# A change to a kernel

A Trainium2 kernel in Tile for eight cores. Each change is traced through the code before it is run; then its result is given, and at the end why.

## The inputs

From the reference program:

~~~python
kernel_name = 'mk_adaln_d1_jaxref_r4_500914'
~~~

The reference program's inputs, by name, type and shape, before any split over the cores:

~~~text
L0_attn_x: bfloat16 [4, 1024, 256]
L0_attn_norm_w: bfloat16 [256]
L0_attn_norm_b: bfloat16 [256]
L0_attn_in_proj_w: bfloat16 [256, 1024]
L0_attn_conv_w: bfloat16 [512, 4]
L0_attn_conv_b: bfloat16 [512]
L0_attn_x_proj_w: bfloat16 [512, 160]
L0_attn_dt_proj_w: bfloat16 [128, 512]
L0_attn_dt_proj_b: bfloat16 [512]
L0_attn_A_log: bfloat16 [512, 16]
L0_attn_D_param: bfloat16 [512]
L0_attn_out_proj_w: bfloat16 [512, 256]
L0_ffn_Wp1: bfloat16 [256, 128]
L0_ffn_bp1: bfloat16 [128]
L0_ffn_Wp2: bfloat16 [128, 8]
L0_ffn_bp2: bfloat16 [8]
L0_ffn_W1: bfloat16 [8, 256, 512]
L0_ffn_b1: bfloat16 [8, 512]
L0_ffn_W2: bfloat16 [8, 512, 256]
L0_ffn_b2: bfloat16 [8, 256]
L0_ffn_Wo: bfloat16 [256, 256]
L0_ffn_bo: bfloat16 [256]
L0_c: bfloat16 [4, 256]
L0_wmod: bfloat16 [256, 1536]
~~~

## The kernel

This version passes the check below. Parts that the changes do not touch are left out, as marked.

~~~python
import concourse.bass as bass
import concourse.tile as tile
from concourse import mybir
from concourse.libnrt import (
    PhysicalAddress,
    get_dma_mask_from_physical,
    logical_to_physical_core_id,
)
BF = mybir.dt.bfloat16
F32 = mybir.dt.float32
U32 = mybir.dt.uint32
ALU = mybir.AluOpType
AF = mybir.ActivationFunctionType
ET = mybir.EngineType
L = 1024
NS = 16
def input_shard_spec():
    ab = ("core_a", "core_b")
    return {
        "L0_attn_x": (ab, None, None),
        "L0_c": (ab, None),
        "L0_attn_dt_proj_w": (None, "hbm"),
        "L0_attn_dt_proj_b": ("hbm",),
        "L0_attn_A_log": ("hbm", None),
        "L0_attn_D_param": ("hbm",),
    }
def _peer(arm, rank):
    lg = arm.logical - arm.logical % 8 + rank
    phys = logical_to_physical_core_id(lg % 128, arm.node_id_4, trn_type="TRN2")
    pa = PhysicalAddress.from_phys(phys, node_id=arm.node_id_4)
    mask = get_dma_mask_from_physical(arm.pa.phys, phys)
    return pa, mask
def kernel(tc, ins, outs):
    nc = tc.nc
    out = outs[0]
    I = {k[3:]: v[tuple(slice(None) for _ in v.shape)] for k, v in ins.items()}
    pid = nc.partition_id()
    j = pid % 2
    from contextlib import ExitStack
    es = ExitStack()
    with es:
        cst = es.enter_context(tc.sbuf_pool(name="cst", bufs=1))
        dram = es.enter_context(
            tc.tile_pool(name="dram", bufs=1, space=bass.MemoryType.DRAM)
        )
        def T(shape, dt, name, pool=None):
            return (pool or cst).tile(shape, dt, name=name)
        yr = [T([128, 528], BF, "yr%d" % t) for t in range(2)]
        CH = ((0, 1), (1, 2), (2, 3), (3, 4))
        every = [T([128, 7, b - a, 256], BF, "every%d" % a) for a, b in CH]
        xrv = [T([128, 512], BF, "xrv%d" % g) for g in range(2)]
        brv = [T([32, 512], BF, "brv%d" % g) for g in range(2)]
        xsn = [T([128, 512], BF, "xsn%d" % g) for g in range(2)]
        bsn = [T([32, 512], BF, "bsn%d" % g) for g in range(2)]
        cc = es.enter_context(
            tc.collective(
                replica_groups=[list(range(8))],
                shared_outs=[yr[0][:], yr[1][:]]
                + [a[:] for a in every]
                + [a[:] for a in xrv]
# ... lines 61 to 67 left out
        sem_b = cc.sems[8:10]
        scp = es.enter_context(tc.sbuf_pool(name="scanc", bufs=1))
        sp = es.enter_context(tc.sbuf_pool(name="scan", bufs=3))
        head = tc.sbuf_pool(name="head", bufs=1)
        hp = head.__enter__()
# ... lines 73 to 79 left out
        for a, b in ((0, 2), (2, 4)):
            nc.sync.dma_start(out=x_all[:, a:b, :], in_=xsrc[:, a:b, :])
        wmod = T([128, 2, 1536], BF, "wmod", hp)
        wmv = I["wmod"].rearrange("(k p) n -> p k n", p=128)
        nc.sync.dma_start(out=x_all[:, 4:8, :], in_=xsrc[:, 4:8, :])
        nc.scalar.dma_start(out=wmod[:, :, 0:512], in_=wmv[:, :, 0:512])
        in_w = T([128, 2, 256], BF, "in_w", hp)
# ... lines 87 to 90 left out
        HO = ((0, j * 256), (1, 256 - j * 256))
# ... lines 92 to 100 left out
        ident = T([128, 128], BF, "ident")
# ... lines 102 to 183 left out
        onec = T([128, 1], F32, "onec")
        nc.vector.memset(onec[:], 1.0)
        onesm = T([128, 128], F32, "onesm")
        nc.gpsimd.memset(onesm[:], 1.0 / 256.0)
        hnT = T([128, 2, 4 + L], BF, "hnT", hp)
        nc.vector.memset(hnT[:, :, 0:4], 0.0)
        csr = T([128, 2, 128], BF, "csr", hp)
        a1 = T([128, 256], BF, "a1", hp)
# ... lines 192 to 198 left out
        a2T = T([128, 2], F32, "a2T")
        negA = T([128, 2, NS], F32, "negA")
        st = T([128, 8, 6], F32, "st", hp)
        mv = T([128, 8, 2], F32, "mv", hp)
# ... lines 203 to 208 left out
        h_all = T([128, 8, 256], BF, "h_all", hp)
        hn = T([128, 8, 256], BF, "hn", hp)
        Wf = T([128, 4, 2, 256], BF, "Wf", hp)
        nwf = T([128, 2], F32, "nwf", hp)
        nbf = T([128, 2], F32, "nbf", hp)
        cbf = T([128, 2], F32, "cbf", hp)
        dtbf = T([128, 2], F32, "dtbf")
        dparf = T([128, 2], F32, "dparf", hp)
        u = T([128, 2, L], BF, "u")
        sres = T([128, 2, L], BF, "sres")
        BCT = T([32, L], BF, "BCT", hp)
        Bl = T([128, 8, NS], BF, "Bl")
        Blf = T([128, 8, 3], F32, "Blf")
        cdram = dram.tile([16, L], BF, name="cdram")
        delta = T([128, 2, L], BF, "delta")
        duT = T([128, 8, 256], BF, "duT")
        crep = T([128, NS, L], BF, "crep", scp)
        diagB = T([128, NS, 8, 128], BF, "diagB", scp)
        diagD = T([128, 2, 128], BF, "diagD")
        V = nc.vector
        def mod_mm(c0, n):
            pm = psw.tile([128, 512], F32, name="w")
            for k in range(2):
                nc.tensor.matmul(
                    pm[:, 0:n],
                    csr[:, k, :],
                    wmod[:, k, c0 : c0 + n],
                    start=(k == 0),
                    stop=(k == 1),
                )
            return pm
        def warmup(n):
            warm = psh.tile([128, 512], F32, name="pa", bufs=2)
            for _ in range(n):
                nc.tensor.matmul(
                    warm[:], csr[:, 0, :], wmod[:, 0, 0:512], start=True, stop=True
                )
        def bn_head(src, st, t):
            V.bn_stats(out=st[:, t, :], in_=src[:, t, :])
        def ag_head(st, mv, ts):
            for t in ts:
                V.bn_aggr(out=mv[:, t, :], in_=st[:, t, :])
        def rstd_head(mv, rs, g):
            gs = slice(4 * g, 4 * g + 4)
            nc.scalar.activation(rs[:, gs], mv[:, gs, 1], AF.Ln, bias=epsc[:])
            nc.scalar.activation(rs[:, gs], rs[:, gs], AF.Exp, scale=-0.5)
        def nmr_head(mv, rs, nm, g):
            gs = slice(4 * g, 4 * g + 4)
            V.scalar_tensor_tensor(
                nm[:, gs], mv[:, gs, 0], -1.0, rs[:, gs], op0=ALU.mult, op1=ALU.mult
            )
        def ts_on(eng, dst, src, mv, rs, t):
            eng.tensor_scalar(
                dst[:, t, :],
                src[:, t, :],
                mv[:, t, 0:1],
                rs[:, t : t + 1],
                op0=ALU.subtract,
                op1=ALU.mult,
            )
        def ts_act(dst, src, nm, rs, t):
            nc.scalar.activation(
                dst[:, t, :], src[:, t, :], AF.Identity,
                bias=nm[:, t : t + 1], scale=rs[:, t : t + 1],
            )
        def modul(g):
            hv = h_all[:, 4 * g : 4 * g + 4, :]
            V.tensor_tensor(
                hv, hv, a1[:].unsqueeze(1).to_broadcast([128, 4, 256]), op=ALU.mult
            )
            V.tensor_tensor(
                hv, hv, sa[:].unsqueeze(1).to_broadcast([128, 4, 256]), op=ALU.add
            )
        def conv_fold(t, k):
            osl = slice(128 * t, 128 * t + 128)
            cwt = cwr[:, 512 * t : 512 * t + 512].rearrange("p (o k) -> p k o", k=4)
            nc.gpsimd.tensor_tensor(
                Wf[:, :, k, osl],
                in_w[:, k, osl].unsqueeze(1).to_broadcast([128, 4, 128]),
                cwt,
                op=ALU.mult,
            )
        def GS(g):
            return slice(512 * g, 512 * g + 512)
        def transposes(g):
            for k in range(2):
                pt = psw.tile([128, 512], BF, name="w")
# ... lines 296 to 306 left out
                else:
                    V.tensor_scalar(
                        o, pt[:], nwf[:, k : k + 1], nbf[:, k : k + 1],
                        op0=ALU.mult, op1=ALU.add,
                    )
        def in_proj(g, t):
            px = psh.tile([128, 512], F32, name="pa" if t == 0 else "pb", bufs=2)
            for k in range(2):
                for tap in range(4):
                    o = 1 + tap + 512 * g
                    nc.tensor.matmul(
                        px[:],
                        Wf[:, tap, k, 128 * t : 128 * t + 128],
                        hnT[:, k, o : o + 512],
                        start=(k == 0 and tap == 0),
                        stop=(k == 1 and tap == 3),
                    )
            nc.scalar.activation(u[:, t, GS(g)], px[:], AF.Silu, bias=cbf[:, t : t + 1])
        def res_mm(g, t):
            px = psh.tile([128, 512], F32, name="pa", bufs=2)
            for k in range(2):
                nc.tensor.matmul(
                    px[:],
                    in_wr[:, k, 128 * t : 128 * t + 128],
                    hnT[:, k, 4 + 512 * g : 516 + 512 * g],
                    start=(k == 0),
                    stop=(k == 1),
                )
            return px
        def res_evac(g, t, px):
            nc.scalar.copy(out=sres[:, t, GS(g)], in_=px[:])
        pdc = {}
        def x_proj(g):
            pd = psh.tile([128, 512], F32, name="pd", bufs=1)
            for t in range(2):
                nc.tensor.matmul(
                    pd[:], xw[:, t, 0:128], u[:, t, GS(g)], start=(t == 0), stop=(t == 1)
                )
            V.tensor_copy(out=xsn[g][:], in_=pd[:])
            pc = psh.tile([32, 512], F32, name="pc", bufs=1)
            for t in range(2):
                nc.tensor.matmul(
                    pc[:], xw[:, t, 128:160], u[:, t, GS(g)], start=(t == 0), stop=(t == 1)
                )
            nc.scalar.copy(out=bsn[g][:], in_=pc[:])
            for arm in tc.SwitchCoreId([ET.Pool]):
                r = arm.logical % 8
                pa, mask = _peer(arm, r ^ 1)
                for dst, src, sem in ((xrv[g], xsn[g], sem_x[g]), (brv[g], bsn[g], sem_b[g])):
                    cc.remote_dma(
                        dst[:], src[:], remote_sem=sem, pid=pa.pnc,
                        routing_id=pa.rid, dma_engine_mask=mask,
                    )
                cc.wait_inc(sem_x[g], bin(mask).count("1"), acquire=[xrv[g][:]])
                cc.wait_inc(sem_b[g], bin(mask).count("1"), acquire=[brv[g][:]])
            pdc[g] = (pd, pc)
        def x_sum(g):
            V.tensor_tensor(xrv[g][:], pdc[g][0][:], xrv[g][:], op=ALU.add)
        def bc_sum(g):
            V.tensor_tensor(BCT[:, GS(g)], pdc[g][1][:], brv[g][:], op=ALU.add)
            nc.sync.dma_start(out=cdram[:, GS(g)], in_=BCT[16:32, GS(g)])
        def b_tr(g):
            pbl = psw.tile([128, 4, 32], BF, name="w")
            for b in range(4):
                nc.tensor.transpose(
                    pbl[:, b, :],
                    BCT[:, 512 * g + 128 * b : 512 * g + 128 * b + 128],
                    ident[0:32, 0:32],
                )
            return pbl
        def b_evac(g, pbl):
            V.tensor_copy(out=Bl[:, 4 * g : 4 * g + 4, :], in_=pbl[:, :, 0:16])
        def dt_mm(t, g, pool, name):
            pz = pool.tile([128, 512], F32, name=name, bufs=2)
            nc.tensor.matmul(
                pz[:], dtw[:, 128 * t : 128 * t + 128], xrv[g][:], start=True, stop=True
            )
            return pz
        def dt_act(t, g, pz):
            nc.scalar.activation(
                delta[:, t, GS(g)], pz[:], AF.Softplus, bias=dtbf[:, t : t + 1]
            )
        def du_mul(t, g):
            du = sp.tile([128, 512], BF, name="mm", bufs=5)
            V.tensor_tensor(du[:], delta[:, t, GS(g)], u[:, t, GS(g)], op=ALU.mult)
            return du
        def du_tr(du):
            pt = psw.tile([128, 512], BF, name="w")
            for b in range(4):
                nc.tensor.transpose(
                    pt[:, 128 * b : 128 * b + 128],
                    du[:, 128 * b : 128 * b + 128],
                    ident[:],
                )
            return pt
        def du_evac(t, g, pt):
            o = duT[:, 4 * g : 4 * g + 4, 128 * t : 128 * t + 128]
            i_ = pt[:].rearrange("p (b d) -> p b d", b=4)
            if t == 0:
                V.tensor_copy(out=o, in_=i_)
            else:
                nc.scalar.copy(out=o, in_=i_)
        def diag(n, g):
            nc.gpsimd.affine_select(
                out=diagB[:, n, 4 * g : 4 * g + 4, :],
                in_=Bl[:, 4 * g : 4 * g + 4, n : n + 1].to_broadcast([128, 4, 128]),
                compare_op=ALU.is_equal,
                fill=0.0,
                base=0,
                pattern=[[0, 4], [-1, 128]],
                channel_multiplier=1,
            )
        owg = T([128, 4, 256], BF, "owg")
# ... lines 420 to 437 left out
        def pre2():
            nc.scalar.copy(out=wp1f[:], in_=wp1[:])
            nc.scalar.copy(out=wp2f[:], in_=wp2[:])
            nc.scalar.copy(out=bp1f[:], in_=bp1[:])
            nc.scalar.copy(out=bp2f[:], in_=bp2[:])
            for k in range(2):
                nc.scalar.activation(
                    wp1a[:, k, :], wp1[:, k, :], AF.Identity, scale=a2T[:, k : k + 1]
                )
        def pre2b():
            pcm = psw.tile([128, 128], F32, name="w")
            for k in range(2):
                nc.tensor.matmul(
                    pcm[:], onesm[:], wp1a[:, k, :], start=(k == 0), stop=(k == 1)
                )
            pb1 = psw.tile([128, 1], F32, name="w")
            for k in range(2):
                nc.tensor.matmul(
                    pb1[:], wp1f[:, k, :], sbT[:, k : k + 1], start=(k == 0), stop=(k == 1)
                )
            return pcm, pb1
        def pre2c(pcm, pb1):
            nc.vector.tensor_tensor(
                wp1a[:], wp1a[:], pcm[:].unsqueeze(1).to_broadcast([128, 2, 128]),
                op=ALU.subtract,
            )
            nc.vector.tensor_tensor(bp1f[:], bp1f[:], pb1[:], op=ALU.add)
        def pre3():
            ptb = psw.tile([128, 6, 8], BF, name="w")
            for f in range(4):
                nc.tensor.transpose(
                    ptb[:, f, :], b1r[:, 128 * f : 128 * f + 128], ident[0:8, 0:8]
                )
            for f in range(2):
                nc.tensor.transpose(
                    ptb[:, 4 + f, :], b2r[:, 128 * f : 128 * f + 128], ident[0:8, 0:8]
                )
            return ptb
        def pre3b(ptb):
            nc.scalar.copy(out=b1T[:].rearrange("p e f -> p f e"), in_=ptb[:, 0:4, :])
            nc.scalar.copy(out=b2T[:].rearrange("p e f -> p f e"), in_=ptb[:, 4:6, :])
        def gate_vec(g_, gtmp):
            V.tensor_scalar(gtmp, g_, 0.0, 2.0, op0=ALU.is_ge, op1=ALU.mult)
            V.scalar_tensor_tensor(g_, g_, -1.0, g_, op0=ALU.mult, op1=ALU.max)
            V.tensor_scalar(g_, g_, 0.25, None, op0=ALU.max)
            V.scalar_tensor_tensor(g_, gtmp, -1.0, g_, op0=ALU.add, op1=ALU.mult)
# ... lines 484 to 498 left out
        nc.scalar.copy(out=sa[:], in_=pm[:, 0:256])
# ... lines 500 to 514 left out
        nc.scalar.copy(out=ga[:], in_=pm[:, 0:256])
        nc.scalar.copy(out=bgs[:], in_=pm[:, 256:512])
# ... lines 517 to 519 left out
        nc.scalar.copy(out=gb[:], in_=pm[:, 256:512])
        pcol = psw.tile([128, 2, 2], F32, name="w")
# ... lines 522 to 533 left out
        V.tensor_copy(out=nwf[:], in_=nw[:])
        V.tensor_copy(out=nbf[:], in_=nb[:])
# ... lines 536 to 539 left out
        V.tensor_copy(out=sbT[:], in_=pcol[:, 0, :])
# ... lines 541 to 549 left out
        V.tensor_copy(out=cbf[:], in_=cb[:])
        V.tensor_copy(out=dtbf[:], in_=dtb[:])
        V.tensor_copy(out=dparf[:], in_=dpar[:])
        for t in range(2):
            V.tensor_scalar(
                diagD[:, t, :], ident[:], dparf[:, t : t + 1], None, op0=ALU.mult
            )
        for t in range(4, 8):
            ts_on(V, hn, h_all, mv2, rs2, t)
        in_proj(0, 0)
        in_proj(0, 1)
        transposes(1)
        in_proj(1, 0)
        gate_vec(ga[:], gtmp[:])
        gab = ga[:].unsqueeze(1).to_broadcast([128, 4, 256])
        V.tensor_tensor(owg[:], ow[:], gab, op=ALU.mult)
        x_proj(0)
# ... lines 567 to 575 left out
        V.scalar_tensor_tensor(gb[:], gb[:], -1.0, gb[:], op0=ALU.mult, op1=ALU.max)
        V.tensor_scalar(gb[:], gb[:], 0.25, None, op0=ALU.max)
        for n in range(5):
            diag(n, 0)
# ... lines 580 to 582 left out
        r01 = res_mm(0, 1)
        res_evac(0, 1, r01)
        x_sum(1)
        bc_sum(1)
        dt_act(0, 1, dt_mm(0, 1, psh, "pb"))
        nc.scalar.preload_act_table_set("exp_and_others")
        for n in range(NS):
            nc.sync.dma_start(
                out=crep[:, n, :], in_=cdram[n : n + 1, :].to_broadcast([128, L])
            )
        du0 = du_mul(0, 0)
        r10 = res_mm(1, 0)
        pbl = b_tr(1)
        pt0 = du_tr(du0)
        du1 = du_mul(0, 1)
        b_evac(1, pbl)
        V.tensor_copy(out=Blf[:], in_=Bl[:, :, 13:16])
        r11 = res_mm(1, 1)
        du_evac(0, 0, pt0)
        pt1 = du_tr(du1)
        du_evac(0, 1, pt1)
        V.scalar_tensor_tensor(gb[:], gtmp[:], -1.0, gb[:], op0=ALU.add, op1=ALU.mult)
        for n in range(3):
            diag(n, 1)
        dA_first = sp.tile([128, L], F32, name="dA", bufs=4)
        nc.scalar.activation(dA_first[:], delta[:, 0, :], AF.Exp, scale=negA[:, 0, 0:1])
        res_evac(1, 0, r10)
        res_evac(1, 1, r11)
        ms_cm.__exit__(None, None, None)
        psh_cm.__exit__(None, None, None)
        head.__exit__(None, None, None)
        late = es.enter_context(tc.sbuf_pool(name="late", bufs=1, reuse_waits="tile"))
        psy_cm = tc.psum_pool(name="psy", bufs=1, reuse_waits="tile")
        psy = psy_cm.__enter__()
        psb_cm = tc.psum_pool(name="psb", bufs=2, reuse_waits="tile")
        psb = psb_cm.__enter__()
        w1 = T([128, 8, 2, 512], BF, "w1", late)
        nc.sync.dma_start(
            out=w1[:], in_=I["ffn_W1"].rearrange("e (k p) f -> p e k f", p=128)
        )
        w2 = T([128, 8, 4, 256], BF, "w2", late)
        nc.sync.dma_start(
            out=w2[:], in_=I["ffn_W2"].rearrange("e (k p) f -> p e k f", p=128)
        )
        ygo = [T([128, 512], BF, "ygo%d" % t) for t in range(2)]
        ygs = [T([128, 528], BF, "ygs%d" % t) for t in range(2)]
        def lhs(dt, sl):
            return ygo[dt][:, sl] if dt < 2 else yr[dt - 2][:, sl]
        def lhs_last(dt):
            return (ygs[dt] if dt < 2 else yr[dt - 2])[:, 527:528]
        def po_acc(dt, last=False, tiles=range(4)):
            for i in tiles:
                nc.tensor.matmul(
                    po[i // 2][:, i % 2, :],
                    lhs(dt, slice(128 * i, 128 * i + 128)),
                    owg[:, dt, :],
                    start=False,
                    stop=last and i % 2 == 1,
                )
        def po_init():
            for h in range(2):
                p = psw.tile([128, 2, 256], F32, name="w")
                po.append(p)
                for i in range(2):
                    nc.tensor.matmul(
                        p[:, i, :], ident[:], x_all[:, bass.ds(j * 4 + (2 * h + i), 1), :],
                        start=(i == 0), stop=False
                    )
                    nc.tensor.matmul(
                        p[:, i, :], ident[:], gah[:, 2 * h + i, :], start=False, stop=False
                    )
        def exchange(t):
            for arm in tc.SwitchCoreId([ET.Pool]):
                r = arm.logical % 8
                pa, mask = _peer(arm, r ^ 1)
                cc.remote_dma(
                    yr[t][:], ygs[t][:], remote_sem=sem_y[t], pid=pa.pnc,
                    routing_id=pa.rid, dma_engine_mask=mask,
                )
                cc.wait_inc(sem_y[t], bin(mask).count("1"), acquire=[yr[t][:]])
        ms_cm = tc.manual_schedule(
            engines={ET.Pool, ET.PE, ET.DVE, ET.Activation}
        )
        ms_cm.__enter__()
        LAG = 4
        DVE_N = (2, 4, 7, 11, 31)
        pys = [None, None]
        mms = {}
        def acc(s):
            t, n = divmod(s, NS)
            if n == 0:
                py = psy.tile([128, L], F32, name="py")
                pys[t] = py
                for g in range(2):
                    nc.tensor.matmul(
                        py[:, GS(g)], diagD[:, t, :], u[:, t, GS(g)], start=True, stop=False
                    )
            py = pys[t]
            for g in range(2):
                nc.tensor.matmul(
                    py[:, GS(g)], ident[:], mms[s][:, GS(g)],
                    start=False, stop=(n == NS - 1),
                )
        def gate(t, py):
            nc.vector.tensor_tensor(
                ygs[t][:, 0:512],
                py[:, bass.ds(512 - j * 512, 512)],
                sres[:, t, bass.ds(512 - j * 512, 512)],
                op=ALU.mult,
            )
            nc.vector.tensor_tensor(
                ygs[t][:, 512:528], py[:, 1008:1024], sres[:, t, 1008:1024], op=ALU.mult
            )
            nc.vector.tensor_tensor(
                ygo[t][:],
                py[:, bass.ds(j * 512, 512)],
                sres[:, t, bass.ds(j * 512, 512)],
                op=ALU.mult,
            )
        K = {}
        def diag_act(n, g):
            for b in range(4 * g, 4 * g + 4):
                nc.scalar.activation(
                    diagB[:, n, b, :], ident[:], AF.Copy, scale=Blf[:, b, n - 13 : n - 12]
                )
        def hooks(s):
            if 8 <= s < 14:
                diag_act(13 + (s - 8) // 2, s % 2)
            if s == 1:
                K["z"] = [dt_mm(1, g, psw, "w") for g in range(2)]
            if s == 2:
                nc.scalar.activation(gb3[:], gb[:], AF.Identity, scale=0.3)
            if s == 3:
                for g in range(2):
                    dt_act(1, g, K["z"][g])
            if s == 5:
                K["t0"] = du_tr(du_mul(1, 0))
            if s == 6:
                K["t1"] = du_tr(du_mul(1, 1))
            if s == 7:
                for t in range(2):
                    nc.scalar.activation(sres[:, t, :], sres[:, t, :], AF.Silu)
            if s == 9:
                du_evac(1, 0, K["t0"])
            if s == 10:
                du_evac(1, 1, K["t1"])
            if s == 16:
                K["tb"] = pre3()
            if s == 17:
                pre2()
            if s == 21:
                K["p"] = pre2b()
            if s == 22:
                pre2c(*K["p"])
            if s == 24:
                pbo = psw.tile([128, 256], F32, name="w")
                nc.tensor.matmul(pbo[:], one1[:], bo[:], start=True, stop=True)
                K["bo"] = pbo
            if s == 27:
                nc.scalar.copy(out=bob[:], in_=K["bo"][:])
            if s == 19:
                pre3b(K["tb"])
            if s == 16 + LAG:
                yb = sp.tile([128, L], BF, name="mm", bufs=5)
                nc.scalar.copy(out=yb[:], in_=pys[0][:])
                gate(0, yb)
            if s == 24 + LAG:
                po_init()
            if s == 25 + LAG:
                po_acc(0)
            if s == 26 + LAG:
                po_acc(2)
        for s in range(2 * NS):
            t, n = divmod(s, NS)
            if s == 0:
                dA = dA_first
            else:
                dA = sp.tile([128, L], F32, name="dA", bufs=4)
                nc.scalar.activation(
                    dA[:], delta[:, t, :], AF.Exp, scale=negA[:, t, n : n + 1]
                )
            last_dA = dA
            pbu = psb.tile([128, L], F32, name="pbu")
            if s >= 26:
                nc.tensor.matmul(
                    pbu[:, 0:512], ident[:], u[:, 0, 0:512], start=True, stop=True
                )
            for blk in range(8):
                nc.tensor.matmul(
                    pbu[:, 128 * blk : 128 * blk + 128],
                    duT[:, blk, 128 * t : 128 * t + 128],
                    diagB[:, n, blk, :],
                    start=True,
                    stop=True,
                )
            if s == 16 + LAG:
                hooks(s)
            if s >= LAG:
                acc(s - LAG)
            if s != 16 + LAG:
                hooks(s)
            hh = sp.tile([128, L], BF, name="hh", bufs=4)
            nc.vector.tensor_tensor_scan(
                out=hh[:],
                data0=dA[:],
                data1=pbu[:],
                initial=0.0,
                op0=ALU.mult,
                op1=ALU.add,
            )
            mm = sp.tile([128, L], BF, name="mm", bufs=5)
            mms[s] = mm
            eng = nc.vector if s in DVE_N else nc.gpsimd
            if s == 2 * NS - 1:
                for g in range(2):
                    V.tensor_tensor(
                        mm[:, GS(g)], hh[:, GS(g)], crep[:, n, GS(g)], op=ALU.mult
                    )
            else:
                eng.tensor_tensor(mm[:], hh[:], crep[:, n, :], op=ALU.mult)
            if t == 0 and n + 3 < 13:
                diag(n + 3, 1)
            if t == 0 and n + 5 < 13:
                diag(n + 5, 0)
            if s == 18 + LAG:
                exchange(0)
        for s in range(2 * NS - LAG, 2 * NS):
            if s == 2 * NS - 2:
                idle = psb.tile([128, L], F32, name="pbu")
                for _ in range(6):
                    nc.tensor.matmul(
                        idle[:, 0:512], ident[:], u[:, 0, 0:512], start=True, stop=True
                    )
            acc(s)
        nc.gpsimd.tensor_tensor(bgs[:], gb[:], bgs[:], op=ALU.mult)
        nc.gpsimd.tensor_tensor(bob[:], bob[:], gb3[:], op=ALU.mult)
        nc.gpsimd.tensor_tensor(gba2[:], gb[:], gba2[:], op=ALU.mult)
        gate(1, pys[1])
        exchange(1)
        ms_cm.__exit__(None, None, None)
        psb_cm.__exit__(None, None, None)
        psy_cm.__exit__(None, None, None)
        ps2 = es.enter_context(tc.psum_pool(name="ps2", bufs=1, reuse_waits="tile"))
        dumg = T([1, 1], F32, "dumg", late)
        nc.scalar.activation(dumg[:], last_dA[0:1, 0:1], AF.Gelu)
        mt_cm = tc.manual_schedule(
# ... lines 829 to 831 left out
        V = nc.vector
        xs_ = T([128, 2, 2], F32, "xs_", late)
        ms = T([128, 2], F32, "ms", late)
        vr = T([128, 1], F32, "vr", late)
        gr = T([128, 1], F32, "gr", late)
        mx = T([1, 8], F32, "mx", late)
        ix = T([1, 8], U32, "ix", late)
        nt = T([128, 4, 256], BF, "nt", late)
        st3 = T([128, 4, 6], F32, "st3", late)
        mv3 = T([128, 4, 2], F32, "mv3", late)
        rs3 = T([128, 4], F32, "rs3", late)
        nm3 = T([128, 4], F32, "nm3", late)
        rT = [T([128, 512], BF, "rT%d" % q, late) for q in range(2)]
        fin = [T([128, b - a, 256], BF, "fin%d" % a, late) for a, b in CH]
        h2T = [
            sp.tile([128, 2, 128 * (b - a)], BF, name="mm", bufs=5) for a, b in CH
        ]
        aT = [
            sp.tile([128, 4, 128 * (b - a)], BF, name="dA", bufs=4) for a, b in CH
        ]
        def warm2(n):
            w = ps2.tile([128, 512], F32, name="pF", bufs=3)
            for _ in range(n):
                nc.tensor.matmul(w[:], ident[:], u[:, 0, 0:512], start=True, stop=True)
        po_acc(1)
        plc = ps2.tile([128, 2], F32, name="pR")
        def plc_part(dts):
            for dt in dts:
                for k in range(2):
                    ks = slice(128 * k, 128 * k + 128)
                    if dt < 0:
                        l_ = x_all[:, 7, ks] if dt == -2 else gahl[:, ks]
                        r_ = ident[:, 127:128]
                    else:
                        l_ = owg[:, dt, ks]
                        r_ = lhs_last(dt)
# ... lines 868 to 872 left out
        lt = ps2.tile([1, 8], F32, name="pF", bufs=3)
        nc.tensor.matmul(lt[:], one1f[:], bp2f[:], start=True, stop=False)
        V.tensor_tensor(
            wog[:], wo[:], gb3[:].unsqueeze(1).to_broadcast([128, 2, 256]), op=ALU.mult
        )
        plc_part((3,))
        po_acc(3, last=True, tiles=(0, 1))
        V.tensor_copy(out=xs_[:, :, 0], in_=plc[:])
        V.tensor_tensor(xs_[:, :, 1], xs_[:, :, 0], xs_[:, :, 0], op=ALU.mult)
        rt = ps2.tile([128, 16], F32, name="pR")
# ... lines 883 to 887 left out
        rz = ps2.tile([128, 1], F32, name="pF", bufs=3)
# ... lines 889 to 892 left out
        def pv(i):
            return po[i // 2][:, i % 2, :]
        def bn(i):
            V.bn_stats(out=st3[:, i, :], in_=pv(i))
        def nt_dve(i):
            V.tensor_scalar(
                nt[:, i, :], pv(i), mv3[:, i, 0:1], rs3[:, i : i + 1],
                op0=ALU.subtract, op1=ALU.mult,
            )
        def nt_act(i):
            nc.scalar.activation(
                nt[:, i, :], pv(i), AF.Identity,
                bias=nm3[:, i : i + 1], scale=rs3[:, i : i + 1],
            )
        def tr(c):
            a, b = CH[c]
            p2 = ps2.tile([128, 2, 128 * (b - a)], BF, name="pT" if c == 0 else "pR", bufs=2 if c == 0 else 1)
            for i in range(a, b):
                for k in range(2):
                    nc.tensor.transpose(
                        p2[:, k, 128 * (i - a) : 128 * (i - a) + 128],
                        nt[:, i, 128 * k : 128 * k + 128],
                        ident[:],
                    )
            return p2
        def h2_evac(c, p2, on_act):
            for k in range(2):
                if on_act[k] is None:
                    continue
                if on_act[k]:
                    nc.scalar.activation(
                        h2T[c][:, k, :], p2[:, k, :], AF.Identity,
                        bias=sbT[:, k : k + 1], scale=a2T[:, k : k + 1],
                    )
                else:
                    V.tensor_scalar(
                        h2T[c][:, k, :], p2[:, k, :], a2T[:, k : k + 1], sbT[:, k : k + 1],
                        op0=ALU.mult, op1=ALU.add,
                    )
        base = [sp.tile([128, 2, 256], F32, name="dA", bufs=4) for _ in range(2)]
        def base_part(h):
            hs = slice(2 * h, 2 * h + 2)
            nc.gpsimd.tensor_tensor(
                base[h][:], nt[:, hs, :], gba2[:].unsqueeze(1).to_broadcast([128, 2, 256]),
                op=ALU.mult,
            )
            nc.gpsimd.tensor_tensor(
                base[h][:], base[h][:], bgs[:].unsqueeze(1).to_broadcast([128, 2, 256]),
                op=ALU.add,
            )
        def base_add(h):
            V.tensor_tensor(base[h][:], base[h][:], po[h][:], op=ALU.add)
        def aggr(a, b):
            for i in range(a, b):
                V.bn_aggr(out=mv3[:, i, :], in_=st3[:, i, :])
            V.tensor_scalar(rs3[:, a:b], mv3[:, a:b, 1], 1e-5, None, op0=ALU.add)
            nc.gpsimd.tensor_tensor(rs3[:, a:b], rs3[:, a:b], mhalf[:, a:b], op=ALU.pow)
        bn(0)
        aggr(0, 1)
        V.tensor_copy(out=ms[:, 0:1], in_=rt[:, 0:1])
        V.tensor_scalar(ms[:, 1:2], rt[:, 1:2], 1e-5, None, op0=ALU.add)
        V.scalar_tensor_tensor(
            vr[:], ms[:, 0:1], ms[:, 0:1], ms[:, 1:2], op0=ALU.mult, op1=ALU.subtract
        )
        V.tensor_scalar(vr[:], vr[:], -1.0, 1e-5, op0=ALU.mult, op1=ALU.max)
        nc.gpsimd.tensor_tensor(vr[:], vr[:], mhalf[:, 0:1], op=ALU.pow)
        warm2(4)
        bn(1)
# ... lines 961 to 963 left out
        aggr(1, 4)
        nc.gpsimd.tensor_tensor(bgs[:], bgs[:], bob[:], op=ALU.add)
        nc.scalar.activation(gr[:], rz[:], AF.Gelu, bias=bp1f[:], scale=vr[:])
        p2 = tr(0)
        nc.tensor.matmul(lt[:], gr[:], wp2f[:], start=False, stop=True)
        h2_evac(0, p2, (True, None))
        V.max(out=mx[:], in_=lt[:])
        V.max_index(out=ix[:], in_max=mx[:], in_values=lt[:])
# ... lines 972 to 975 left out
        def w1_part(c, f):
            a, b = CH[c]
            pf = ps2.tile([128, 128 * (b - a)], F32, name="pF", bufs=3)
# ... lines 979 to 989 left out
        def w2_part(c, on_act):
            a, b = CH[c]
            tk = slice(128 * a, 128 * b)
            for q in range(2):
                pq = ps2.tile([128, 128 * (b - a)], F32, name="pT", bufs=2)
# ... lines 995 to 1035 left out
        def fin_part(c):
            p = psw.tile([128, 256], F32, name="w") if c > 0 else ps2.tile(
# ... lines 1038 to 1049 left out
        def tr_evac(c, on_act):
            h2_evac(c, tr(c), on_act)
# ... lines 1052 to 1095 left out
~~~

## The check

Each version is built for the chip and then run in the instruction-level simulator with its race detector on. The run must end, and the outputs must be finite and agree with the reference within bounds. A version can fail by a data race, a semaphore race, a deadlock, NaN or inf, wrong values, a read of memory that it has not written, or a refusal by the build. The simulator fills memory that was never written with NaN and refuses most reads of bytes that still belong to an earlier tile. Tile gives a tile its slot at its first write; tiles of one tag take their slots in the order in which the code first writes them, while other ready work may be reordered; a deadlock over slots is found when the kernel is built.

## Change 1, to the kernel above

~~~diff
--- before.py
+++ after.py
@@ -14,6 +14,7 @@
 ET = mybir.EngineType
 L = 1024
 NS = 16
+PAIR = (3, 5, 7, 9, 11, 13, 15)
 def input_shard_spec():
     ab = ("core_a", "core_b")
     return {
@@ -50,8 +51,6 @@
         every = [T([128, 7, b - a, 256], BF, "every%d" % a) for a, b in CH]
         xrv = [T([128, 512], BF, "xrv%d" % g) for g in range(2)]
         brv = [T([32, 512], BF, "brv%d" % g) for g in range(2)]
-        xsn = [T([128, 512], BF, "xsn%d" % g) for g in range(2)]
-        bsn = [T([32, 512], BF, "bsn%d" % g) for g in range(2)]
         cc = es.enter_context(
             tc.collective(
                 replica_groups=[list(range(8))],
@@ -217,15 +216,26 @@
         u = T([128, 2, L], BF, "u")
         sres = T([128, 2, L], BF, "sres")
         BCT = T([32, L], BF, "BCT", hp)
-        Bl = T([128, 8, NS], BF, "Bl")
+        Bl = T([128, 8, 2 * NS], BF, "Bl")
         Blf = T([128, 8, 3], F32, "Blf")
+        xsn = [hn[:, 2 * g : 2 * g + 2, :].rearrange("p a c -> p (a c)") for g in range(2)]
+        bsn = [hn[0:32, 4 + 2 * g : 6 + 2 * g, :].rearrange("p a c -> p (a c)") for g in range(2)]
+        BCTp = Wf[0:32, 0:2, :, :].rearrange("p w k c -> p w (k c)")
         cdram = dram.tile([16, L], BF, name="cdram")
+        cdramp = dram.tile([16, L], BF, name="cdramp")
+        par = T([128, 1], F32, "par")
+        Gs = T([128, 8], F32, "Gs")
+        Gb = T([128, 8], BF, "Gb")
+        GBC = T([128, 8, len(PAIR)], F32, "GBC")
+        hps = [T([128, 516], BF, "hp%d" % i, scp) for i in range(3)]
         delta = T([128, 2, L], BF, "delta")
         duT = T([128, 8, 256], BF, "duT")
         crep = T([128, NS, L], BF, "crep", scp)
         diagB = T([128, NS, 8, 128], BF, "diagB", scp)
         diagD = T([128, 2, 128], BF, "diagD")
         V = nc.vector
+        for h_ in hps:
+            nc.gpsimd.memset(h_[:, 0:1], 0.0)
         def mod_mm(c0, n):
             pm = psw.tile([128, 512], F32, name="w")
             for k in range(2):
@@ -342,19 +352,19 @@
                 nc.tensor.matmul(
                     pd[:], xw[:, t, 0:128], u[:, t, GS(g)], start=(t == 0), stop=(t == 1)
                 )
-            V.tensor_copy(out=xsn[g][:], in_=pd[:])
+            V.tensor_copy(out=xsn[g], in_=pd[:])
             pc = psh.tile([32, 512], F32, name="pc", bufs=1)
             for t in range(2):
                 nc.tensor.matmul(
                     pc[:], xw[:, t, 128:160], u[:, t, GS(g)], start=(t == 0), stop=(t == 1)
                 )
-            nc.scalar.copy(out=bsn[g][:], in_=pc[:])
+            nc.scalar.copy(out=bsn[g], in_=pc[:])
             for arm in tc.SwitchCoreId([ET.Pool]):
                 r = arm.logical % 8
                 pa, mask = _peer(arm, r ^ 1)
                 for dst, src, sem in ((xrv[g], xsn[g], sem_x[g]), (brv[g], bsn[g], sem_b[g])):
                     cc.remote_dma(
-                        dst[:], src[:], remote_sem=sem, pid=pa.pnc,
+                        dst[:], src, remote_sem=sem, pid=pa.pnc,
                         routing_id=pa.rid, dma_engine_mask=mask,
                     )
                 cc.wait_inc(sem_x[g], bin(mask).count("1"), acquire=[xrv[g][:]])
@@ -375,7 +385,7 @@
                 )
             return pbl
         def b_evac(g, pbl):
-            V.tensor_copy(out=Bl[:, 4 * g : 4 * g + 4, :], in_=pbl[:, :, 0:16])
+            V.tensor_copy(out=Bl[:, 4 * g : 4 * g + 4, :], in_=pbl[:])
         def dt_mm(t, g, pool, name):
             pz = pool.tile([128, 512], F32, name=name, bufs=2)
             nc.tensor.matmul(
@@ -387,7 +397,7 @@
                 delta[:, t, GS(g)], pz[:], AF.Softplus, bias=dtbf[:, t : t + 1]
             )
         def du_mul(t, g):
-            du = sp.tile([128, 512], BF, name="mm", bufs=5)
+            du = sp.tile([128, 512], BF, name="mm", bufs=4)
             V.tensor_tensor(du[:], delta[:, t, GS(g)], u[:, t, GS(g)], op=ALU.mult)
             return du
         def du_tr(du):
@@ -586,10 +596,13 @@
         bc_sum(1)
         dt_act(0, 1, dt_mm(0, 1, psh, "pb"))
         nc.scalar.preload_act_table_set("exp_and_others")
-        for n in range(NS):
+        def crep_load(n):
+            src = cdramp if n in PAIR else cdram
             nc.sync.dma_start(
-                out=crep[:, n, :], in_=cdram[n : n + 1, :].to_broadcast([128, L])
-            )
+                out=crep[:, n, :], in_=src[n : n + 1, :].to_broadcast([128, L])
+            )
+        for n in (0, 1, 2, 4):
+            crep_load(n)
         du0 = du_mul(0, 0)
         r10 = res_mm(1, 0)
         pbl = b_tr(1)
@@ -597,6 +610,7 @@
         du1 = du_mul(0, 1)
         b_evac(1, pbl)
         V.tensor_copy(out=Blf[:], in_=Bl[:, :, 13:16])
+        V.tensor_reduce(out=par[:], in_=ident[:, 0:128:2], axis=mybir.AxisListType.X, op=ALU.add)
         r11 = res_mm(1, 1)
         du_evac(0, 0, pt0)
         pt1 = du_tr(du1)
@@ -604,8 +618,12 @@
         V.scalar_tensor_tensor(gb[:], gtmp[:], -1.0, gb[:], op0=ALU.add, op1=ALU.mult)
         for n in range(3):
             diag(n, 1)
-        dA_first = sp.tile([128, L], F32, name="dA", bufs=4)
+        dA_first = sp.tile([128, L], F32, name="dA", bufs=3)
         nc.scalar.activation(dA_first[:], delta[:, 0, :], AF.Exp, scale=negA[:, 0, 0:1])
+        nc.scalar.copy(out=BCTp, in_=BCT[:].rearrange("p (k w) -> p w k", w=2))
+        nc.sync.dma_start(out=cdramp[:], in_=BCTp[16:32, :, :].rearrange("p w k -> p (w k)"))
+        for n in (3,) + tuple(range(5, NS)):
+            crep_load(n)
         res_evac(1, 0, r10)
         res_evac(1, 1, r11)
         ms_cm.__exit__(None, None, None)
@@ -624,6 +642,8 @@
         nc.sync.dma_start(
             out=w2[:], in_=I["ffn_W2"].rearrange("e (k p) f -> p e k f", p=128)
         )
+        dp = T([128, 512], F32, "dp", late)
+        diagG = T([128, 8, 128], BF, "diagG", late)
         ygo = [T([128, 512], BF, "ygo%d" % t) for t in range(2)]
         ygs = [T([128, 528], BF, "ygs%d" % t) for t in range(2)]
         def lhs(dt, sl):
@@ -665,7 +685,10 @@
         )
         ms_cm.__enter__()
         LAG = 4
-        DVE_N = (2, 4, 7, 11, 31)
+        DVE_N = (2, 4)
+        EVEN_V = (3, 5, 7, 9, 11, 13, 31)
+        ODD_V = (3, 5, 7, 9, 11, 13, 31)
+        npair = [0]
         pys = [None, None]
         mms = {}
         def acc(s):
@@ -678,11 +701,60 @@
                         py[:, GS(g)], diagD[:, t, :], u[:, t, GS(g)], start=True, stop=False
                     )
             py = pys[t]
+            if n == 12:
+                for blk in range(8):
+                    nc.tensor.matmul(
+                        py[:, 128 * blk : 128 * blk + 128],
+                        duT[:, blk, 128 * t : 128 * t + 128],
+                        diagG[:, blk, :],
+                        start=False,
+                        stop=False,
+                    )
             for g in range(2):
-                nc.tensor.matmul(
-                    py[:, GS(g)], ident[:], mms[s][:, GS(g)],
-                    start=False, stop=(n == NS - 1),
-                )
+                if n in PAIR:
+                    nc.tensor.matmul(
+                        py[:, GS(g)].rearrange("p (k w) -> p k w", w=2),
+                        ident[:],
+                        mms[s][:, :, 256 * g : 256 * g + 256].rearrange("p w k -> p k w"),
+                        start=False, stop=(n == NS - 1),
+                    )
+                else:
+                    nc.tensor.matmul(
+                        py[:, GS(g)], ident[:], mms[s][:, GS(g)],
+                        start=False, stop=False,
+                    )
+        def two(ap):
+            return ap.rearrange("p (k w) -> p w k", w=2)
+        def delta_pair(t):
+            V.tensor_tensor(
+                dp[:], delta[:, t, 0:L:2], delta[:, t, 1:L:2], op=ALU.add
+            )
+        def g_sum():
+            a = PAIR[0]
+            nc.gpsimd.tensor_tensor(
+                GBC[:], Bl[:, :, a:NS:2], Bl[:, :, NS + a : 2 * NS : 2], op=ALU.mult
+            )
+            V.tensor_reduce(out=Gs[:], in_=GBC[:], axis=mybir.AxisListType.X, op=ALU.add)
+            V.tensor_scalar(Gb[:], Gs[:], par[:], None, op0=ALU.mult)
+        def g_diag(g):
+            nc.gpsimd.affine_select(
+                out=diagG[:, 4 * g : 4 * g + 4, :],
+                in_=Gb[:, 4 * g : 4 * g + 4].unsqueeze(2).to_broadcast([128, 4, 128]),
+                compare_op=ALU.is_equal,
+                fill=0.0,
+                base=0,
+                pattern=[[0, 4], [-1, 128]],
+                channel_multiplier=1,
+            )
+        deferred = []
+        def pair_mults(s, hp_, q):
+            n = s % NS
+            mm = sp.tile([128, 2, 512], BF, name="mm", bufs=4)
+            mms[s] = mm
+            e0 = V if s in EVEN_V else nc.gpsimd
+            e1 = V if s in ODD_V else nc.gpsimd
+            e0.tensor_tensor(mm[:, 0, :], q[:], hp_[:, 0:512], op=ALU.mult)
+            e1.tensor_tensor(mm[:, 1, :], crep[:, n, 512:1024], hp_[:, 1:513], op=ALU.mult)
         def gate(t, py):
             nc.vector.tensor_tensor(
                 ygs[t][:, 0:512],
@@ -708,6 +780,13 @@
         def hooks(s):
             if 8 <= s < 14:
                 diag_act(13 + (s - 8) // 2, s % 2)
+            if s == 2:
+                delta_pair(0)
+                g_sum()
+            if s == 17:
+                delta_pair(1)
+            if s in (12, 13):
+                g_diag(s - 12)
             if s == 1:
                 K["z"] = [dt_mm(1, g, psw, "w") for g in range(2)]
             if s == 2:
@@ -743,7 +822,7 @@
             if s == 19:
                 pre3b(K["tb"])
             if s == 16 + LAG:
-                yb = sp.tile([128, L], BF, name="mm", bufs=5)
+                yb = sp.tile([128, L], BF, name="hh", bufs=3)
                 nc.scalar.copy(out=yb[:], in_=pys[0][:])
                 gate(0, yb)
             if s == 24 + LAG:
@@ -754,10 +833,20 @@
                 po_acc(2)
         for s in range(2 * NS):
             t, n = divmod(s, NS)
+            pair = n in PAIR
             if s == 0:
                 dA = dA_first
+            elif pair:
+                de = sp.tile([128, 2, 512], BF, name="de", bufs=2)
+                nc.scalar.activation(
+                    de[:], two(delta[:, t, :]), AF.Exp, scale=negA[:, t, n : n + 1]
+                )
+                dA = sp.tile([128, 512], F32, name="dAp", bufs=2)
+                nc.scalar.activation(
+                    dA[:], dp[:], AF.Exp, scale=negA[:, t, n : n + 1]
+                )
             else:
-                dA = sp.tile([128, L], F32, name="dA", bufs=4)
+                dA = sp.tile([128, L], F32, name="dA", bufs=3)
                 nc.scalar.activation(
                     dA[:], delta[:, t, :], AF.Exp, scale=negA[:, t, n : n + 1]
                 )
@@ -768,37 +857,68 @@
                     pbu[:, 0:512], ident[:], u[:, 0, 0:512], start=True, stop=True
                 )
             for blk in range(8):
-                nc.tensor.matmul(
-                    pbu[:, 128 * blk : 128 * blk + 128],
-                    duT[:, blk, 128 * t : 128 * t + 128],
-                    diagB[:, n, blk, :],
-                    start=True,
-                    stop=True,
-                )
+                dsl = duT[:, blk, 128 * t : 128 * t + 128]
+                if pair:
+                    for w in range(2):
+                        o = 512 * w + 64 * blk
+                        nc.tensor.matmul(
+                            pbu[:, o : o + 64],
+                            dsl,
+                            diagB[:, n, blk, w:128:2],
+                            start=(w == 0 or blk == 0),
+                            stop=(w == 0),
+                        )
+                else:
+                    nc.tensor.matmul(
+                        pbu[:, 128 * blk : 128 * blk + 128],
+                        dsl,
+                        diagB[:, n, blk, :],
+                        start=True,
+                        stop=True,
+                    )
+            if pair:
+                be = sp.tile([128, 512], BF, name="be", bufs=2)
+                nc.scalar.copy(out=be[:], in_=pbu[:, 0:512])
             if s == 16 + LAG:
                 hooks(s)
             if s >= LAG:
                 acc(s - LAG)
             if s != 16 + LAG:
                 hooks(s)
-            hh = sp.tile([128, L], BF, name="hh", bufs=4)
-            nc.vector.tensor_tensor_scan(
-                out=hh[:],
-                data0=dA[:],
-                data1=pbu[:],
-                initial=0.0,
-                op0=ALU.mult,
-                op1=ALU.add,
-            )
-            mm = sp.tile([128, L], BF, name="mm", bufs=5)
-            mms[s] = mm
-            eng = nc.vector if s in DVE_N else nc.gpsimd
-            if s == 2 * NS - 1:
-                for g in range(2):
-                    V.tensor_tensor(
-                        mm[:, GS(g)], hh[:, GS(g)], crep[:, n, GS(g)], op=ALU.mult
-                    )
+            if pair:
+                prod = sp.tile([128, 512], BF, name="prod", bufs=1)
+                V.tensor_tensor(prod[:], de[:, 1, :], be[:], op=ALU.mult)
+                nc.tensor.matmul(
+                    pbu[:, 512:1024], ident[:], prod[:], start=False, stop=True
+                )
+                q = sp.tile([128, 512], BF, name="q", bufs=2)
+                V.tensor_tensor(q[:], de[:, 0, :], crep[:, n, 0:512], op=ALU.mult)
+                while deferred:
+                    pair_mults(*deferred.pop())
+                hp_ = hps[npair[0] % 3]
+                npair[0] += 1
+                V.tensor_tensor_scan(
+                    out=hp_[:, 1:513],
+                    data0=dA[:],
+                    data1=pbu[:, 512:1024],
+                    initial=0.0,
+                    op0=ALU.mult,
+                    op1=ALU.add,
+                )
+                pair_mults(s, hp_, q)
             else:
+                hh = sp.tile([128, L], BF, name="hh", bufs=3)
+                V.tensor_tensor_scan(
+                    out=hh[:],
+                    data0=dA[:],
+                    data1=pbu[:],
+                    initial=0.0,
+                    op0=ALU.mult,
+                    op1=ALU.add,
+                )
+                mm = sp.tile([128, L], BF, name="mm", bufs=4)
+                mms[s] = mm
+                eng = V if s in DVE_N else nc.gpsimd
                 eng.tensor_tensor(mm[:], hh[:], crep[:, n, :], op=ALU.mult)
             if t == 0 and n + 3 < 13:
                 diag(n + 3, 1)
@@ -836,18 +956,21 @@
         gr = T([128, 1], F32, "gr", late)
         mx = T([1, 8], F32, "mx", late)
         ix = T([1, 8], U32, "ix", late)
-        nt = T([128, 4, 256], BF, "nt", late)
+        nt = sp.tile([128, 4, 256], BF, name="hh", bufs=3)
         st3 = T([128, 4, 6], F32, "st3", late)
         mv3 = T([128, 4, 2], F32, "mv3", late)
         rs3 = T([128, 4], F32, "rs3", late)
         nm3 = T([128, 4], F32, "nm3", late)
-        rT = [T([128, 512], BF, "rT%d" % q, late) for q in range(2)]
-        fin = [T([128, b - a, 256], BF, "fin%d" % a, late) for a, b in CH]
+        rT = [sp.tile([128, 512], BF, name="de", bufs=2) for q in range(2)]
+        fin = [
+            sp.tile([128, b - a, 256], BF, name="q" if a < 2 else "be", bufs=2) for a, b in CH
+        ]
         h2T = [
-            sp.tile([128, 2, 128 * (b - a)], BF, name="mm", bufs=5) for a, b in CH
+            sp.tile([128, 2, 128 * (b - a)], BF, name="mm", bufs=4) for a, b in CH
         ]
         aT = [
-            sp.tile([128, 4, 128 * (b - a)], BF, name="dA", bufs=4) for a, b in CH
+            sp.tile([128, 4, 128 * (b - a)], BF, name="dA" if a < 3 else "prod", bufs=3 if a < 3 else 1)
+            for a, b in CH
         ]
         def warm2(n):
             w = ps2.tile([128, 512], F32, name="pF", bufs=3)
@@ -929,7 +1052,7 @@
                         h2T[c][:, k, :], p2[:, k, :], a2T[:, k : k + 1], sbT[:, k : k + 1],
                         op0=ALU.mult, op1=ALU.add,
                     )
-        base = [sp.tile([128, 2, 256], F32, name="dA", bufs=4) for _ in range(2)]
+        base = [sp.tile([128, 2, 256], F32, name="dAp", bufs=2) for _ in range(2)]
         def base_part(h):
             hs = slice(2 * h, 2 * h + 2)
             nc.gpsimd.tensor_tensor(
~~~

### Trace

1. Hunks, in order.
   - `PAIR` is added. `xsn`/`bsn` leave `cst` and become views of `hn` in pool `head`.
   - `Bl` widens to 32 columns; `BCTp` is a view of `Wf`. New: `cdramp`, `par`, `Gs`, `Gb`, `GBC`, three `hps` with column 0 zeroed.
   - `x_proj` uses the views; `b_evac` copies all 32 columns.
   - Tag `mm` goes 5 to 4, `dA` 4 to 3, `hh` 4 to 3.
   - `crep` loads split between `cdram` and `cdramp`; `par` is reduced from `ident`.
   - `dp` and `diagG` join `late`; `acc` gains a `diagG` term and interleaved reads; `delta_pair`, `g_sum`, `g_diag`, `pair_mults` are new.
   - The loop gains a pair branch with tags `de`, `dAp`, `be`, `prod`, `q`.
   - The tail moves `nt`, `rT`, `fin` onto `sp` tags and gives `base` and the fourth `aT` other `sp` tags.

2. Algebra of a pair. With tokens 2k and 2k+1, odd state is exp(A(d0+d1))·h(2k-1) + exp(A·d1)·b0 + b1. `dA` is `Exp` of `dp`, which holds d0+d1; `prod` is `de[:, 1, :]` times `be` (b0); bank 1 of `pbu` holds b1. The scan writes `hp_[:, 1:513]`, so `hp_[:, 0:512]` is the previous odd state with the zero in front. Even output is C·exp(A·d0)·h(2k-1) + C·b0. The first term is `q` times `hp_[:, 0:512]`. Is C·b0 lost? No: `diagG` adds sum over PAIR of B·C at even tokens. `Bl[:, :, 3:16:2]` has 7 columns and `Bl[:, :, 19:32:2]` has 7, matching `GBC`. `par` is 1 on even partitions because it sums `ident[:, 0:128:2]`, and 128·blk is even. The terms balance.

3. `crep` for pair rows. `BCTp` is [32, 2, 512], evens first; `cdramp` row n gets w-major order from rows 16:32, so `crep[:, n, 0:512]` is C at even tokens. Non-pair rows 0,1,2,4,6,8,10,12,14 still read `cdram`. All 16 rows are loaded: 4 first, then 3 and 5 to 15.

4. `pbu` bits. [128,1024] F32 is two banks. Block 0: w=0 to columns 0:64 with start, w=1 to 512:576 with start, clearing bank 1's bits. Block 1: 576:640 with start=False finds clear bits and overwrites; block 7 ends at 960:1024 likewise. Bank 0's repeated starts clear only bits and nothing accumulates there. The `prod` matmul then finds all 512 bits set and adds. The Trainium skill's PSUM page states this: the first matmul clears its bank's bits, and later ones overwrite where clear and add where set. ACT reads bank 0 for `be`, while that add goes to bank 1, and it also waits on `prod`, which waits on `be`.

5. `acc`. `py[:, GS(g)]` viewed (k w) takes `mms[s]` w-k columns 256g to 256g+256: element 512g+2k+w from mm[w, 256g+k], 512 columns, one bank. `diagG` goes in at n=12 with start=False, after n=0 set the bits. The last n is 15, which is in `PAIR`, so stop is set by that branch; the other branch's `stop=False` never meets n=15.

6. Order of new reads. `delta_pair(0)` sits at s=2 and the first pair is s=3. `delta_pair(1)` sits at s=17, after the s=15 read and before s=19; `delta[:, 1]` comes from s=3. `g_diag` is at s=12 and 13; `acc(12)` runs at s=16 and `acc(28)` in the tail loop. `diagB` 13 is built by `diag_act` at s=8 and 9, 15 at 12 and 13.

7. Slots of `mm` with four. First writes: du0, du1, mm0..mm4, du(1,0), mm5, du(1,1), mm6. At s=4 `acc(0)` precedes mm4. At s=5 `acc(1)` frees mm1, and du(1,0) takes it; mm2, mm3, mm4 and du(1,0) are live. mm5 then needs one: `du_tr` on PE in the same hook frees du(1,0). At s=6 `acc(2)` frees mm2 for du(1,1), whose transpose frees it again for mm6. Would strict rotation deadlock? Then du(1,1) would want mm3's slot, freed by `acc(3)` at s=7, behind `du_tr` on PE: a cycle. Tile's allocator takes slots from a pool of free ones, so a released du slot serves mm5 and the cycle does not form. Steady state: mm[s-3..s-1] plus the new one is four.

8. Slots of the rest. `hh` with three: at s=20 `yb` follows hh16, hh17, hh18 and needs mult 16 on Pool, which needs only `acc(12)` at s=16; `acc(16)` then waits for `py` released by `yb`. No cycle. `prod` with one slot: its matmul on PE comes after `acc(s-4)` and hooks, none of which wait for this step's scan. `q` and `hps` wait on Pool products of earlier pairs, which wait on earlier scans only.

9. ACT order. `be` waits for PE's `pbu` of the same step, which waits for the scan two steps back and for `diagB`; `diag(n, 1)` comes at step n-3. ACT at s=3 then runs `dt_act(1, g)` from PE work of s=1. No engine waits on its own later work.

10. Views in `hn` and `Wf`. `hn` is last read by `transposes(1)`, before `x_proj(0)`. Planes 0:2, 2:4, 4:6, 6:8 are disjoint. `Wf` is last read by `in_proj`, before `BCTp`. Both are ordinary tile accesses, so Tile orders the overwrites.

11. Removed lifetime: could `late` (say `w1`) overwrite `hn` while the outgoing `remote_dma` still reads it? The printed waits `sem_x[g]` and `sem_b[g]` count the peer's arrivals, not the local send. What covers it is Tile's release of `hn`, which depends on all its accessors including `remote_dma` with source `xsn[g]`, and `late` uses `reuse_waits="tile"`. Whether that release counts the send's completion or only its issue is not printed. The risk stays open but no line shows it missing.

12. Operands. Pool touches only SBUF: `mm`, `hps`, `q`, `crep`, `GBC`, `diagG`. Each DVE op has at most one PSUM input (the scan's `data1`). `hp_` at column 1 starts 2 bytes in, which is aligned for bf16. Stride-2 moving operands are legal.

13. Tail. `nt` 2048 B fits `hh`; `rT` 1024 fits `de`; `fin` 512 fits `q`/`be`, two each; `aT` 1024 B: three in `dA`, one in `prod` (1024); `base` 2048 equals `dAp`; four `h2T` fit four `mm`. `last_dA` at s=31 is a `dAp` tile and `dumg` reads it before `base` is written. Parts of w1_part, w2_part and fin_part are left out.

14. Space. `sp` gains 13312 and loses 8192; `hps` adds about 3.1 KiB; `cst` loses 4096 for about 0.6 KiB gained; `late` changes by -2 KiB. Growth is a few KiB and the total cannot be formed.

15. No certain fault was found. The forecast is a pass. The riskiest new access is the send from `hn`, closed as far as the print goes by the tile release under `reuse_waits="tile"`; behind it stand the four `mm` slots, closed by `du_tr` freeing its tile at once.

Verdict before the run: it passes the check (chance of passing: 69 in 100).

### Result

The version passed the check.

## Why change 1 passed

A near version deadlocked:

~~~text
concourse.bass_interp.DeadlockException: Deadlock detected!
Tile py_5269 (needed by I-5270, InstMatmult from kernel.py::700) is waiting for a slot of tag 'py' (without tag= or offset=, a tile's tag is its name) of pool 'psy' (bufs=1); all of that tag's slots are held by py_4792.
Tile mm_5264 (needed by I-5265, InstTensorCopy from kernel.py::826) is waiting for a slot of tag 'mm' (without tag= or offset=, a tile's tag is its name) of pool 'scan' (bufs=4); all of that tag's slots are held by mm_5174, mm_5198, mm_5215, mm_5250.
If the tiles on a line above must be live at the same time, raise bufs= for their tag or give some of them another tag.
[cut]
~~~

From that version to this one:

~~~diff
--- before.py
+++ after.py
@@ -823,5 +823,5 @@
                 pre3b(K["tb"])
             if s == 16 + LAG:
-                yb = sp.tile([128, L], BF, name="mm", bufs=4)
+                yb = sp.tile([128, L], BF, name="hh", bufs=3)
                 nc.scalar.copy(out=yb[:], in_=pys[0][:])
                 gate(0, yb)
~~~

The place most easily broken is `if s == 16 + LAG`, step 20. There `hooks(20)` runs before `acc(16)`, because `acc(16)` allocates the second `py` and tag `py` has `bufs=1`. The first `py` goes free only after `nc.scalar.copy(out=yb[:], in_=pys[0][:])` reads it.

At that point `acc` has consumed products up to 15, so the products of steps 16 to 19 fill all four `mm` slots. In the near version `yb` was a fifth `mm` tile. It waited for product 16 to be released by `acc(16)`, which waited for `py`, which waited for `yb`. The message prints both halves: `py_5269` blocked by `py_4792`, and `mm_5264` (an InstTensorCopy) blocked by four held `mm` tiles. That these four are products 16 to 19 is counted from the code.

The line that keeps it right is `yb = sp.tile([128, L], BF, name="hh", bufs=3)`. Step 19 is a pair step and writes no `hh`, so the three earlier holders are the tiles of steps 16, 17 and 18. The first is released by the Pool product of step 16, which needs no `py`. The kernel before the change had `bufs=5` for `mm`, so `yb` took the fifth slot.

The deciding rule, from the code and the message: a tile must not wait for a slot whose release depends on that tile.

The trace in hindsight. The forecast was right. Step 8 decided it: it puts `yb` after the `hh` tiles of steps 16, 17 and 18, frees the first through the Pool product of step 16, and notes that `acc(16)` waits for `py`. Step 7's count of four live `mm` tiles is the other half, though the closing step does not join the two and ranks the send from `hn` higher.

The last sentence of step 8 does not match the code. `EVEN_V` and `ODD_V` put both products of the pairs at steps 3 to 13 and 31 on DVE, not on Pool, and each product also waits for an `mm` slot, which an earlier `acc` or `du_tr` on PE frees. The conclusion of step 8 stands, because those `acc` and `du_tr` calls come earlier in PE's order.

Step 10 partly rested on left-out lines: the body of `transposes` and the later `in_proj` call. Step 7's choice of a free slot over strict rotation is borne out by the build. Step 11's doubt about the send's lifetime raised no report in the simulator; on a chip it is not run.

To carry over. When a pool tag loses a buffer, count the live tiles at every other user of that tag, above all a one-off tile whose write frees a single-slot PSUM tile that the consumer of the held tiles needs.
